# Attention layer followed by a top-two mixture of experts with normalisation

A Trainium2 kernel in raw Bass, and a series of changes to it. Each change is traced through the code, then its result is given.

The kernel runs attention over head groups, then projects the result, adds the residual, normalises and routes each token to two of eight experts. Routed rows are scattered by DMA into expert regions of `slots_x`; for each of 39 slot tiles the Tensor engine applies the two expert matrices, with operands split into a rounded part and a remainder, while the Scalar and Vector engines round, rectify, square and scale. GPSIMD loads and splits expert weights into three rotating block groups, then gathers the two expert rows of every token from `slots_y` and accumulates them onto `x1`. Sixteen output tiles are normalised in the batches of `END_BATCHES` and stored by the sync engine. Every engine has its own instruction stream, and explicit semaphore counts order the engines' accesses to shared buffers.

## The inputs

The reference program's inputs, by name, type and shape:

~~~text
L0_attn_x: float32 [4, 512, 512]
L0_attn_Wq: float32 [512, 2048]
L0_attn_Wk: float32 [512, 2048]
L0_attn_Wv: float32 [512, 2048]
L0_attn_Wproj: float32 [2048, 512]
L0_attn_q_rms_w: float32 [128]
L0_attn_k_rms_w: float32 [128]
L0_attn_subln_w: float32 [128]
L0_ffn_w_router: float32 [512, 8]
L0_ffn_w_fc: float32 [8, 512, 512]
L0_ffn_w_proj: float32 [8, 512, 512]
~~~

## The kernel

This version passes the check below. Parts that the changes do not touch are left out, as marked.

~~~python
from contextlib import ExitStack
import numpy as np
import concourse.bass as bass
from concourse import mybir
dt = mybir.dt
F32, F32R = dt.float32, dt.float32r
ALU = mybir.AluOpType
ACT = mybir.ActivationFunctionType
AX = mybir.AxisListType
P = 128
B, T, C = 4, 512, 512
H, D = 16, 128
EPS = 1e-5
NT = B * T // P
TB = T // P
CT = C // P
HG = 4
NHG = H // HG
GW = HG * D
MASKED = 1e30
GROUP_SLOPE = 2.0 ** (-HG / 2)
E = 8
F = 512
FT = F // P
SLOT_TILES = 2 * NT + E - 1
REGION_TILES = NT + 1
SPARE_TILE = E * REGION_TILES
CLEAR_STEPS = NT - 3
CLEARED = SLOT_TILES // CLEAR_STEPS
EARLY_PADS = 3
WHOLE = 2.0 ** 23
HALF_TILE = (P - 1) / (2.0 * P)
WB = 24
RAW = 8
W_ROUNDS = NHG * CT
YB = 4
def proj_block(s):
    return (s % 3) * CT + s // 3 if s < 3 * CT else s
def expert_block(e):
    return (CT + FT) * ((e + 2) % 3)
def one(ap):
    return ap.rearrange("p o c -> p (o c)")
def rows_of(ap):
    return ap.rearrange("o p c -> (o p) c")
def attention_phase(nc, sem, x_t, w_all, qk_w, consts, y_scratch, ident, w_raw, w_hi, w_lo, early_loaded, subln_d, subln, yn):
# ... lines 46 to 48 left out
    with ctx:
        def sb(name, shape, dtype=F32):
            return ctx.enter_context(nc.sbuf_tensor(name, shape, dtype))
# ... lines 52 to 80 left out
        def ps(name):
            return ctx.enter_context(nc.psum_tensor(name, [P, GW], F32))
# ... lines 83 to 107 left out
        def w_block(group_parity, m, c):
            return group_parity * 3 * CT + m * CT + c
        def raw_block(it, m):
            return ((it + 1) % 2) * CT + m
        FIRST = ((1, 0), (0, CT), (2, 0))
        last_it = its - 1
        @block.sync
        def _(sp):
# ... lines 116 to 131 left out
            sp.wait_ge(w_ready, CT)
            sp.dma_start(w_raw[:, 0:CT, :], first[2]).then_inc(w_first[2], 16)
            for n in (2, 3):
                sp.wait_ge(x_ready, n - 1)
                sp.dma_start(x_raw[:, n % 2, :], x_t[n]).then_inc(x_loaded[n % 2], 16)
            def body(it, last):
# ... lines 138 to 140 left out
                for i in range(TB):
                    if last and i == 1:
                        sp.wait_ge(w_ready, last_it * 3 + 3 * CT)
                        sp.wait_ge(y_stored[1], 16 * (((NHG - 1) * NT + 1) // 2 + 2))
                        sp.dma_start(w_raw[:, CT:2 * CT, :], y_of_tile[0]).then_inc(early_loaded, 16)
                    if not last:
                        sp.wait_ge(x_ready, it * TB + i + 3)
# ... lines 148 to 158 left out
        def _(act):
            def square(out, src, projected, count, done):
                if projected is not None:
                    act.wait_ge(projected, count)
                nc.scalar.activation(out[:, :, 0:D], src[:, :].rearrange("p (h d) -> p h d", h=HG), ACT.Square,
                                     scale=float(D) ** -0.5).then_inc(done, 1)
            def round_x(parity, loaded):
                act.wait_ge(x_loaded[parity], loaded)
                nc.scalar.activation(x_hi[:, parity, :], x_raw[:, parity, :], ACT.Copy).then_inc(x_rounded, 1)
            def round_k(parity, i, count):
                act.wait_ge(k_turned, count)
                nc.scalar.activation(
                    kt_hi[:, bass.ds(parity, 1), :, i * P:(i + 1) * P].rearrange("p a h t -> p (a h) t"),
                    kt_ps[:, :].rearrange("p (h t) -> p h t", h=HG), ACT.Copy).then_inc(k_rounded, 1)
            def round_q(i, count):
                act.wait_ge(q_turned, count)
                out = qt_first if i == 0 else qt_hi[:, :, :]
                nc.scalar.activation(out, qt_ps[:, :].rearrange("p (h t) -> p h t", h=HG),
                                     ACT.Copy, scale=q_scale[:, 0:1]).then_inc(q_rounded, 1)
            def keep_v(parity, i, count):
                act.wait_ge(v_projected, count)
                nc.scalar.activation(one(vs[:, bass.ds(parity, 1), i, :]), v_ps[:, :], ACT.Copy)\
                    .then_inc(v_ready, 1)
# ... lines 182 to 190 left out
            for sq in (ksq, qsq):
                nc.scalar.activation(sq[:, :, D], half[:, :], ACT.Copy, scale=-2 * EPS).then_inc(set_up, 1)
            round_x(0, 16)
            round_first(*FIRST[0])
# ... lines 195 to 206 left out
            def body(it, last):
                for i in range(TB):
# ... lines 209 to 218 left out
                    def keep_prob_t(h):
                        act.wait_ge(probs_turned, n * HG + h + 1)
                        nc.scalar.activation(prob_t[:, 0:width], prob_ps[:, 0:width], ACT.Copy)\
                            .then_inc(prob_t_ready, 1)
# ... lines 223 to 232 left out
                    if i < 3:
                        act.wait_ge(w_loaded, it * 16 + 16)
                        nc.scalar.activation(
                            one(w_hi[:, bass.ds(w_block((it // CT + 1) % 2, i, it % CT), 1), :]),
                            one(w_raw[:, bass.ds(raw_block(it, i), 1), :]), ACT.Copy).then_inc(w_rounded, 1)
                    softmax(2)
                    if ahead:
# ... lines 240 to 255 left out
        def _(pool):
            def rstd(ms, r, summed, ready, count):
                pool.wait_ge(summed, count)
                nc.gpsimd.tensor_tensor(r, ms, half[:, :], ALU.pow).then_inc(ready, 1)
            def rstd_y(count):
                rstd(y_ms, y_r, y_summed, y_rstd, count)
            def rstd_kq(count):
                rstd(k_ms, k_r, k_summed, k_rstd, count)
                rstd(q_ms, q_r, q_summed, q_rstd, count)
            def body(it, last):
                for i in range(TB):
                    rstd_y(it * TB + i + 1)
                    if not (last and i == TB - 1):
                        rstd_kq(it * TB + i + 2)
# ... lines 270 to 276 left out
        def _(dve):
            def heads(ap):
                return ap.rearrange("p (h d) -> p h d", h=HG)
            def row_means(sq, ms, squared, count, done):
                dve.wait_ge(squared, count)
                nc.vector.tensor_reduce(ms, sq[:, :, :], AX.X, ALU.add).then_inc(done, 1)
            def normalise(out, src, r, ready, count, done):
                dve.wait_ge(ready, count)
                nc.vector.tensor_tensor(heads(out), heads(src[:, :]),
                                        r.unsqueeze(2).to_broadcast([P, HG, D]), ALU.mult).then_inc(done, 1)
            def split_x(parity, count):
                dve.wait_ge(x_rounded, count)
                nc.vector.tensor_tensor(x_lo[:, parity, :], x_raw[:, parity, :], x_hi[:, parity, :],
                                        ALU.subtract).then_inc(x_ready, 1)
            def split_q(i, count):
                dve.wait_ge(q_rounded, count)
# ... lines 293 to 298 left out
            def keep_first_k(count):
                dve.wait_ge(k_rounded, count)
                nc.vector.tensor_copy(kt_first[:, :, :].rearrange("p h t -> p (h t)"), kt_ps[:, :]).then_inc(k_first_kept, 1)
            def split_k(parity, i, count):
                dve.wait_ge(k_rounded, count)
                hi, lo = (t[:, bass.ds(parity, 1), :, i * P:(i + 1) * P].rearrange("p a h t -> p (a h) t")
                          for t in (kt_hi, kt_lo))
                nc.vector.tensor_tensor(lo, kt_ps[:, :].rearrange("p (h t) -> p h t", h=HG), hi, ALU.subtract)\
                    .then_inc(k_ready, 1)
# ... lines 308 to 310 left out
            def split_first(s, m, at):
                for c in range(CT):
                    dve.wait_ge(w_rounded, s * CT + c + 1)
                    blk = w_block(0, m, c)
                    nc.vector.tensor_tensor(w_lo[:, blk, :], w_raw[:, at + c, :], w_hi[:, blk, :],
                                            ALU.subtract).then_inc(w_ready, 1)
            split_x(0, 1)
            split_first(0, *FIRST[0])
            split_first(1, *FIRST[1])
            dve.wait_ge(const_loaded, 64)
            nc.vector.tensor_tensor(q_scale[:, :], qkw[:, 0:1], qkw[:, 1:2], ALU.mult).then_inc(scale_set, 1)
            dve.wait_ge(scale_set, 1)
            nc.vector.tensor_scalar(q_scale[:, :], q_scale[:, :], -float(D) ** -0.5, None, ALU.mult)\
# ... lines 324 to 347 left out
            def body(hg, b, last):
                it = hg * B + b
                for i in range(TB):
# ... lines 351 to 354 left out
                    def logits(h):
                        dve.wait_ge(scored, n * HG + h + 1)
                        dve.nop(nofuse=True)
                        nc.vector.tensor_tensor_reduce(
                            out=logit[:, 0:width], in0=score_ps[:, 0:width],
                            in1=bias[:, h, T - width:T], scale=1.0, scalar=3e38,
                            op0=ALU.add, op1=ALU.min, accum_out=least[:, h:h + 1]).then_inc(logits_ready, 1)
                    logits(0)
                    row_means(ysq, y_ms, y_squared, n + 1, y_summed)
# ... lines 364 to 383 left out
                    if i < 3:
                        dve.wait_ge(w_rounded, it * 3 + 3 * CT + i + 1)
                        blk = w_block((hg + 1) % 2, i, b)
                        nc.vector.tensor_tensor(
                            one(w_lo[:, bass.ds(blk, 1), :]), one(w_raw[:, bass.ds(raw_block(it, i), 1), :]),
                            one(w_hi[:, bass.ds(blk, 1), :]), ALU.subtract).then_inc(w_ready, 1)
            set_biases()
            with dve.Fori(0, NHG - 1) as hg:
# ... lines 392 to 401 left out
        def _(pe):
            def project(out, m, x_buf, parity, first=0, last=3 * CT):
                for s in range(first, last):
                    c, part = divmod(s, 3)
# ... lines 406 to 409 left out
            def turn(out, src, done):
                for h in range(HG):
                    mm = nc.tensor.transpose(out[:, h * P:(h + 1) * P], src[:, h * D:(h + 1) * D], ident[:, :])
                mm.then_inc(done, 1)
# ... lines 414 to 497 left out
    def wait_for_y(engine):
        engine.wait_ge(y_stored[0], 16 * (its * TB // 2 + 2))
        engine.wait_ge(y_stored[1], 16 * (its * TB // 2 + 1))
    return wait_for_y
def token_steps(engine, step):
# ... lines 503 to 507 left out
    for s in (NT - 2, NT - 1):
        step(s, s % 2, s // 2)
def s_between(s, first, last):
    return first <= s <= last if isinstance(s, int) else first <= 2 and last >= NT - 3
def before_step(s, limit):
    return isinstance(s, int) and s < limit
def mixture_phase(nc, sem, y_scratch, w_last, subln, early_loaded, wait_for_y, x_d, w_router, route_consts, w_experts,
# ... lines 515 to 518 left out
    with ctx:
        def sb(name, shape, dtype=F32):
            return ctx.enter_context(nc.sbuf_tensor(name, shape, dtype))
# ... lines 522 to 563 left out
        def ps(name):
            return ctx.enter_context(nc.psum_tensor(name, [P, C], F32))
# ... lines 566 to 591 left out
        LAST = NHG - 1
        def tile_of(tiles, t):
            return tiles[t] if isinstance(t, int) else rows_of(tiles[bass.ds(t, 1), :, :])
        def route_sync(sp):
            def load_y(t, b):
                src = y_tiles[t] if isinstance(t, int) else \
                    y_tiles[bass.ds(t, 1), :, :, :].rearrange("o p g c -> (o p) g c")
                sp.dma_start(y_raw[:, b, :, :], src).then_inc(y_loaded[b], 16)
            def load_x(t, b):
                sp.dma_start(x_nat[:, b, :], tile_of(x_tiles, t)).then_inc(x_loaded[b], 16)
            sp.dma_start(w_raw[:, 0:CT, :], w_last).then_inc(wp_loaded, 16)
            load_y(1, 1)
            load_x(0, 0)
# ... lines 605 to 609 left out
            def step(s, b, h):
# ... lines 611 to 619 left out
                if s_between(s, 1, CLEAR_STEPS):
                    dst = y_slots[:, (s - 1) * CLEARED:s * CLEARED, :] if isinstance(s, int) else \
                        y_slots[:, bass.ds((s - 1) * CLEARED, CLEARED), :]
                    sp.dma_start(dst, zeros[:, :].unsqueeze(1).to_broadcast([P, CLEARED, C])).then_inc(y_cleared, 16)
            sp.wait_ge(set_up, 5)
            sp.dma_start(slots_g.rearrange("(p k) o -> p (k o)", p=P), zeros[:, 0:SPARE_TILE + 1]).then_inc(g_cleared, 16)
# ... lines 626 to 631 left out
            def round_y(g, count):
                act.wait_ge(y_turned, count)
                nc.scalar.activation(yt_hi[:, g, :], turn_ps[g][:, :], ACT.Copy, scale=subln[:, 0:1])\
                    .then_inc(yt_rounded, 1)
            def keep_x1(t, b):
                act.wait_ge(x1_turned, t + 1)
                nc.scalar.activation(x1_t[:, :], x1_ps[:, :], ACT.Copy).then_inc(x1_t_ready, 1)
                out = x1[:, t, :] if isinstance(t, int) else one(x1[:, bass.ds(t, 1), :])
                nc.scalar.activation(out, x1_now[:, b, :], ACT.Copy).then_inc(x1_kept, 1)
            def second_weight(t, b):
                act.wait_ge(gap_ready, t + 1)
                act.wait_ge(gates_ready, t + 1)
                src = gap[:, t:t + 1] if isinstance(t, int) else gap[:, bass.ds(t, 1)]
                nc.scalar.activation(second[:, b:b + 1], src, ACT.Exp).then_inc(second_ready, 1)
# ... lines 646 to 664 left out
        def route_gpsimd(pool):
            def load_expert(m):
                part = slice(expert_block(0) + m * CT, expert_block(0) + (m + 1) * CT)
                src = w_experts[0, :, m * CT * F:(m + 1) * CT * F].rearrange("p (c f) -> p c f", c=CT)
                pool.dma_start(w_hi[:, part, :], src).then_inc(we_loaded[m], 16)
                pool.dma_start(w_raw[:, (1 - m) * CT:(2 - m) * CT, :], src).then_inc(we_loaded[m], 16)
            def split_expert(m):
                pool.wait_ge(we_loaded[m], 32)
                for c in range(CT):
                    blk = expert_block(0) + m * CT + c
                    nc.gpsimd.tensor_tensor(w_lo[:, blk, :], w_raw[:, (1 - m) * CT + c, :], w_hi[:, blk, :],
                                            ALU.subtract).then_inc(we_split, 1)
            pool.wait_ge(y_turned, NHG)
            load_expert(0)
            pool.wait_ge(wp_ready, HG)
            load_expert(1)
            def inverse_std(t):
                pool.wait_ge(var_ready, t + 1)
                nc.gpsimd.tensor_tensor(var_eps[:, :], mean_var[:, 1:2], eps[:, :], ALU.add).then_inc(var_biased, 1)
                pool.wait_ge(var_biased, t + 1)
                nc.gpsimd.tensor_tensor(rstd[:, :], var_eps[:, :], half[:, :], ALU.pow).then_inc(rstd_ready, 1)
            def dispatch(t, b):
                pool.wait_ge(slots_ready, t + 1)
                pool.nop(nofuse=True)
                for j in range(2):
                    pool.indirect_dma_start(slots_x, bass.IndirectOffsetOnAxis(ap=slot_now[:, b, j:j + 1], axis=0),
                                            x1_now[:, b, :], None).then_inc(dispatched[b], 16)
            def send_gates(t, b):
                pool.wait_ge(gates_ready, t + 3)
                pool.nop(nofuse=True)
                for j in range(2):
                    pool.indirect_dma_start(slots_g, bass.IndirectOffsetOnAxis(ap=slot_now[:, b, j:j + 1], axis=0),
                                            gate_now[:, b, j:j + 1], None).then_inc(gates_sent[b], 16)
            def step(s, b, h):
                if not before_step(s, 1):
# ... lines 700 to 703 left out
                if isinstance(s, int) and s == NT - 2:
                    pool.wait_ge(we_split, CT + FT)
                    pool.dma_start(w_raw[:, :, :].rearrange("p s f -> p (s f)"), w_experts[1])\
                        .then_inc(raw_loaded, 16)
                if not before_step(s, 2):
                    dispatch(s - 2, b)
# ... lines 710 to 718 left out
        def route_vector(dve):
            def split_y(g, count):
                dve.wait_ge(yt_rounded, count)
                nc.vector.scalar_tensor_tensor(yt_lo[:, g, :], turn_ps[g][:, :], subln[:, 0:1],
                                               yt_hi[:, g, :], ALU.mult, ALU.subtract).then_inc(yt_ready, 1)
            def add_residual(t, b, loaded):
                dve.wait_ge(projected, t + 1)
                dve.wait_ge(x_loaded[b], loaded)
                nc.vector.tensor_tensor(res[:, :], out_ps[b][:, :], x_nat[:, b, :], ALU.add).then_inc(summed, 1)
                dve.wait_ge(summed, t + 1)
                nc.vector.bn_stats(stats[:, :], res[:, :]).then_inc(stats_done, 1)
# ... lines 730 to 732 left out
            def layernorm(t, b, sent):
# ... lines 734 to 739 left out
                nc.vector.tensor_scalar(x1_now[:, b, :], res[:, :], mean_var[:, 0:1], rstd[:, 0:1],
                                        ALU.subtract, ALU.mult).then_inc(x1_ready, 1)
            def choose(t):
                dve.wait_ge(routed, t + 1)
# ... lines 744 to 750 left out
                out = gap[:, t:t + 1] if isinstance(t, int) else gap[:, bass.ds(t, 1)]
                nc.vector.tensor_tensor(out, best[:, 1:2], best[:, 0:1], ALU.subtract).then_inc(gap_ready, 1)
                dve.wait_ge(best_placed, t + 1)
                nc.vector.tensor_copy(choice[:, :], best_at[:, 0:2]).then_inc(chosen, 1)
# ... lines 755 to 758 left out
                dve.wait_ge(taken_set, t + 1)
                nc.vector.tensor_tensor(both[:, :], taken[:, 0, :], taken[:, 1, :], ALU.add).then_inc(both_ready, 1)
            def gates(t, b):
                dve.wait_ge(second_ready, t + 1)
                nc.vector.tensor_scalar(either[:, :], second[:, b:b + 1], 1.0, None, ALU.add).then_inc(either_ready, 1)
                dve.wait_ge(either_ready, t + 1)
                nc.vector.reciprocal(gate_now[:, b, 0:1], either[:, :]).then_inc(first_share, 1)
# ... lines 766 to 768 left out
            def place(t, b, sent):
                dve.wait_ge(ranked, t + 1)
                dve.wait_ge(run_ready, t + 1)
                nc.vector.tensor_tensor(next_slot[:, :], rank_ps, run[:, :], ALU.add).then_inc(next_ready, 1)
                nc.vector.tensor_tensor(run[:, :], total_ps, run[:, :], ALU.add).then_inc(run_ready, 1)
                dve.wait_ge(next_ready, t + 1)
                nc.vector.tensor_tensor(pick[:, :, :], taken[:, :, :],
                                        next_slot[:, :].unsqueeze(1).to_broadcast([P, 2, E]), ALU.mult)\
                    .then_inc(picked, 1)
                dve.wait_ge(picked, t + 1)
                nc.vector.tensor_reduce(slot_f[:, :], pick[:, :, :], AX.X, ALU.add).then_inc(slot_summed, 1)
                dve.wait_ge(slot_summed, t + 1)
                dve.wait_ge(gates_sent[b], sent)
# ... lines 782 to 789 left out
                def then(op):
                    steps[0] += 1
                    op.then_inc(table_step, 1)
                    dve.wait_ge(table_step, steps[0])
# ... lines 794 to 823 left out
            for h in range(HG):
                dve.wait_ge(wp_rounded, h + 1)
                blk = proj_block(LAST * HG + h)
                nc.vector.tensor_tensor(w_lo[:, blk, :], w_raw[:, h, :], w_hi[:, blk, :],
                                        ALU.subtract).then_inc(wp_ready, 1)
            def step(s, b, h):
                turning = not (isinstance(s, int) and s == NT - 1)
# ... lines 831 to 861 left out
            def turn_y(src, g):
                for h in range(HG):
                    mm = nc.tensor.transpose(turn_ps[g][:, h * P:(h + 1) * P],
                                             src[:, h * P:(h + 1) * P], ident[:, :])
                mm.then_inc(y_turned, 1)
# ... lines 867 to 874 left out
            def turn_x1(t, b):
                pe.wait_ge(x1_ready, t + 1)
                for c in range(CT):
                    mm = nc.tensor.transpose(x1_ps[:, c * P:(c + 1) * P], x1_now[:, b, c * P:(c + 1) * P], ident[:, :])
                mm.then_inc(x1_turned, 1)
# ... lines 880 to 885 left out
            def rank(t):
                pe.wait_ge(both_ready, t + 1)
                nc.tensor.matmul(rank_ps, before_b[:, :], both[:, :], start=True, stop=True)
                nc.tensor.matmul(total_ps, ones_b[:, :], both[:, :], start=True, stop=True).then_inc(ranked, 1)
# ... lines 890 to 918 left out
        WT = CT + FT
        gs = sb("gs", [P, YB])
        beyond = sb("beyond", [P, 2 * NT, E - 1])
        shrink = sb("shrink", [P, E - 1])
        shift = sb("shift", [P, 2 * NT])
        place_y = sb("place_y", [P, 2 * NT])
        slot_y = sb("slot_y", [P, 2, NT], dt.uint32)
        negative = sb("negative", [P, P], F32R)
        due_f = sb("due_f", [P, NT, 2])
        due = sb("due", [P, 2, NT], dt.int32)
        xs, hid, yo = y_raw[:, 0, 0:2, :], y_raw[:, 0, 2:4, :], y_raw[:, 1, :, :]
        xt_hi, ht_hi = yt_hi[:, 0:2, :], yt_hi[:, 2:4, :]
        xt_lo, ht_lo = yt_lo[:, 0:2, :], yt_lo[:, 2:4, :]
        relu = x_nat[:, 0, :]
        end_stats = sb("stats3", [P, NT, 6])
        end_mean_var = sb("mean_var3", [P, NT, 2])
        end_var = sb("var_eps3", [P, NT])
        RB, GB = 4, 8
        END_BATCHES = ((0, 4), (4, 8), (8, 12), (12, 14), (14, 16))
        end_half = sb("half3", [P, RB])
        end_rstd = sb("rstd3", [P, NT])
        xt_ps, h_ps = turn_ps[0:2], turn_ps[2:4]
        ht_ps, ye_ps = [out_ps[0], x1_ps], [out_ps[1], router_ps]
        end_set_up = sem("e_set_up")
        table_done = sem("slot_step")
        slots_known = sem("slots_known")
        g_loaded = [sem(f"g_loaded{y}") for y in range(YB)]
        we_cast = sem("we_loaded")
        xs_loaded = [sem("xs_loaded0"), sem("xs_loaded1")]
        xs_turned, xt_rounded, xt_ready = sem("xs_turned"), sem("xt_rounded"), sem("xt_ready")
        up_done, relu_done, hid_ready = sem("up_done"), sem("relu_done"), sem("hid_ready")
        hid_turned, ht_rounded, ht_ready = sem("hid_turned"), sem("ht_rounded"), sem("ht_ready")
        down_done, yo_ready = sem("down_done"), sem("yo_ready")
        negative_set, x_rest, hid_rest = sem("negative_set"), sem("x_rest"), sem("hid_rest")
        yo_stored = [sem(f"yo_stored{y}") for y in range(YB)]
        second_gathered = [sem(f"second_gathered{t}") for t in range(GB)]
        first_gathered, end_stats_done = [sem("first_gathered0"), sem("first_gathered1")], sem("e_stats_done")
        end_var_ready, end_var_biased, end_rstd_ready = sem("e_var_ready"), sem("e_var_biased"), sem("e_rstd_ready")
        fin_ready = sem("fin_ready")
        fin_stored = sem("fin_stored")
        g_slots = slots_g.rearrange("(k p) c -> k p c", p=P)
        y_slot = slots_y.rearrange("(k p) c -> k p c", p=P)
        out_tiles = out_d.rearrange("(t p) c -> t p c", p=P)
        LOOPED = (SLOT_TILES - 4) // YB
        ALONE = SLOT_TILES - 3
        def slot_steps(engine, slot_step):
            with engine.Fori(0, LOOPED) as quad:
                for y in range(YB):
                    slot_step(quad * YB + y, y % 2, quad * 2 + y // 2, y, quad)
            for k in range(YB * LOOPED, SLOT_TILES):
                slot_step(k, k % 2, k // 2, k % YB, k // YB)
        def alone(k):
            return isinstance(k, int) and k >= ALONE
        def more(k, ahead):
            return (k if isinstance(k, int) else YB * LOOPED - 1) + ahead < SLOT_TILES
        def slots_sync(sp):
            for y in range(YB):
                sp.nop(nofuse=True).then_inc(yo_stored[y], 16)
            def tile_at(k):
                return sp.value_load(from_tile[0:1, k:k + 1] if isinstance(k, int) else from_tile[0:1, bass.ds(k, 1)],
                                     min_val=0, max_val=SPARE_TILE)
            def load_rows(at, b):
                sp.dma_start(xs[:, b, :], rows_of(x_slots[bass.ds(at, 1), :, :])).then_inc(xs_loaded[b], 16)
            def load_gates(at, y):
                sp.dma_start(gs[:, y:y + 1], rows_of(g_slots[bass.ds(at, 1), :, :])).then_inc(g_loaded[y], 16)
# ... lines 984 to 988 left out
                    sp.wait_ge(padded[k], 16)
                else:
                    sp.wait_ge(padded[EARLY_PADS], 16 * (E - EARLY_PADS + 1))
                at = tile_at(k)
                if k >= 2:
                    sp.wait_ge(xs_turned, k - 1)
                load_rows(at, k % 2)
                if k == 1:
                    for e in range(EARLY_PADS, E):
                        pad(sp, e)
            for b in range(2):
                sp.wait_ge(gates_sent[b], 32 * (NT // 2))
            for k in range(YB):
                load_gates(tile_at(k), k)
            def slot_step(k, b, h, y, q):
                if more(k, 4):
                    at = tile_at(k + 4)
                if more(k, 4):
                    sp.wait_ge(xs_turned, k + 3)
                    sp.nop(nofuse=True)
                    load_rows(at, b)
                sp.wait_ge(yo_ready, k + 1)
                sp.nop(nofuse=True)
                out = y_slot[k] if isinstance(k, int) else rows_of(y_slot[bass.ds(k, 1), :, :])
                sp.dma_start(out, yo[:, y, :]).then_inc(yo_stored[y], 16)
                if more(k, 4):
                    load_gates(at, y)
            sp.wait_ge(y_cleared, 16 * CLEAR_STEPS)
            slot_steps(sp, slot_step)
            for t in range(NT):
                sp.wait_ge(fin_ready, t + 1)
                sp.dma_start(out_tiles[t], x1[:, t, :]).then_inc(fin_stored, 16)
            sp.wait_ge(fin_stored, 16 * NT)
        def slots_gpsimd(pool):
            def load_and_split(e, end):
                blk = expert_block(e)
                src = w_experts[e] if isinstance(e, int) else rows_of(w_experts[bass.ds(e, 1), :, :])
                if not (isinstance(e, int) and e == 1):
                    pool.dma_start(w_raw[:, :, :].rearrange("p s f -> p (s f)"), src).then_inc(raw_loaded, 16)
                if end is not None:
                    pool.wait_ge(down_done, end)
                    pool.nop(nofuse=True)
                hi = w_hi[:, blk:blk + WT, :] if isinstance(e, int) else w_hi[:, bass.ds(blk, WT), :]
                pool.dma_start(hi.rearrange("p s f -> p (s f)"), src).then_inc(we_cast, 16)
                pool.wait_ge(raw_loaded, 16 * e)
                pool.wait_ge(we_cast, 16 * e)
                for s in range(WT):
                    hi, lo = (w[:, blk + s, :] if isinstance(e, int) else one(w[:, bass.ds(blk + s, 1), :])
                              for w in (w_hi, w_lo))
                    nc.gpsimd.tensor_tensor(lo, w_raw[:, s, :], hi, ALU.subtract).then_inc(we_split, 1)
                pool.wait_ge(we_split, WT * e + WT)
            for b in range(2):
                pool.wait_ge(xs_loaded[b], 16)
            for e in (1, 2):
                load_and_split(e, None)
            pool.wait_ge(tables_known, 1)
            with pool.Fori(3, E) as e:
                end = pool.value_load(end_i[0:1, bass.ds(e - 3, 1)], min_val=1, max_val=SLOT_TILES)
                load_and_split(e, end)
            def rows_stored(j, t):
                end = pool.value_load(due[0:1, j, t:t + 1], min_val=1, max_val=SLOT_TILES)
                for y in range(YB):
                    pool.wait_ge(yo_stored[y], (end + (YB - 1 - y)) // YB * 16 + 16)
                pool.nop(nofuse=True)
            def gather(t, j, done):
                pool.indirect_dma_start(x1[:, t, :], None, slots_y,
                                        bass.IndirectOffsetOnAxis(ap=slot_y[:, j, t:t + 1], axis=0),
                                        compute_op=ALU.add).then_inc(done, 16)
            def end_inverse_std(first, last):
                pool.wait_ge(end_var_biased, last)
                nc.gpsimd.tensor_tensor(end_rstd[:, first:last], end_var[:, first:last], end_half[:, 0:last - first],
                                        ALU.pow).then_inc(end_rstd_ready, last - first)
            pool.wait_ge(slots_known, 2)
            pool.wait_ge(x1_kept, NT)
            pool.wait_ge(end_set_up, 1)
            for t in range(NT):
                if t % 2 == 0:
                    rows_stored(0, t + 1)
                gather(t, 0, first_gathered[t // GB])
            for t in range(NT):
                if t % 2 == 0:
                    rows_stored(1, t + 1)
                if t % GB == 0:
                    pool.wait_ge(first_gathered[t // GB], 16 * GB)
                if t >= GB:
                    pool.wait_ge(second_gathered[t - GB], 16)
                gather(t, 1, second_gathered[t % GB])
                for first, last in END_BATCHES:
                    if t == last + 2:
                        end_inverse_std(first, last)
            end_inverse_std(NT - 4, NT - 2)
            end_inverse_std(NT - 2, NT)
        def slots_scalar(act):
            act.nop(nofuse=True).then_inc(hid_ready, 1)
            nc.scalar.activation(negative[:, :], ident[:, :], ACT.Copy, scale=-1.0).then_inc(negative_set, 1)
            def round_x(b, count):
                act.wait_ge(xs_turned, count)
                nc.scalar.activation(xt_hi[:, b, :], xt_ps[b][:, :], ACT.Copy).then_inc(xt_rounded, 1)
            def rectify(b, k):
                act.wait_ge(up_done, k + 1)
                act.wait_ge(hid_ready, k + 1)
                nc.scalar.activation(relu[:, :], h_ps[b][:, :], ACT.Relu).then_inc(relu_done, 1)
            round_x(0, 1)
            rectify(0, 0)
            round_x(1, 2)
            def slot_step(k, b, h, y, q):
                act.wait_ge(hid_turned, k + 1)
                nc.scalar.activation(ht_hi[:, b, :], ht_ps[b][:, :], ACT.Copy).then_inc(ht_rounded, 1)
                if alone(k):
                    act.wait_ge(hid_rest, k - ALONE + 1)
                    nc.scalar.activation(ht_lo[:, b, :], ht_ps[b][:, :], ACT.Copy).then_inc(ht_ready, 1)
                if more(k, 1):
                    rectify(1 - b, k + 1)
                    if alone(k):
                        act.wait_ge(relu_done, k + 2)
                        nc.scalar.activation(hid[:, 1 - b, :], relu[:, :], ACT.Square).then_inc(hid_ready, 1)
                if more(k, 2):
                    round_x(b, k + 3)
                    if alone(k):
                        act.wait_ge(x_rest, k - ALONE + 1)
                        nc.scalar.activation(xt_lo[:, b, :], xt_ps[b][:, :], ACT.Copy).then_inc(xt_ready, 1)
                act.wait_ge(down_done, k + 1)
                act.wait_ge(yo_stored[y], q * 16 + 16)
                act.wait_ge(g_loaded[y], q * 16 + 16)
                nc.scalar.activation(yo[:, y, :], ye_ps[b][:, :], ACT.Copy, scale=gs[:, y:y + 1]).then_inc(yo_ready, 1)
            slot_steps(act, slot_step)
        def slots_vector(dve):
            steps = [0]
            def then(op):
                steps[0] += 1
                op.then_inc(table_done, 1)
                dve.wait_ge(table_done, steps[0])
            nc.vector.memset(end_half[:, :], -0.5).then_inc(end_set_up, 1)
            all_slots = slot[:, :, :].rearrange("p t j -> p (t j)")
            then(nc.vector.tensor_tensor(beyond[:, :, :], all_slots.unsqueeze(2).to_broadcast([P, 2 * NT, E - 1]),
                                         bases[:, 1:E].unsqueeze(1)
                                         .to_broadcast([P, 2 * NT, E - 1]), ALU.is_gt))
            then(nc.vector.tensor_scalar(shrink[:, :], n_tiles[:, 0:E - 1], -float(REGION_TILES), float(P),
                                         ALU.add, ALU.mult))
            then(nc.vector.tensor_tensor(beyond[:, :, :], beyond[:, :, :],
                                         shrink[:, :].unsqueeze(1).to_broadcast([P, 2 * NT, E - 1]), ALU.mult))
            then(nc.vector.tensor_reduce(shift[:, :], beyond[:, :, :], AX.X, ALU.add))
# ... lines 1131 to 1142 left out
            def split_x(b, count):
                dve.wait_ge(xt_rounded, count)
                nc.vector.tensor_tensor(xt_lo[:, b, :], xt_ps[b][:, :], xt_hi[:, b, :], ALU.subtract)\
                    .then_inc(xt_ready, 1)
            def square(b, count):
                dve.wait_ge(relu_done, count)
                nc.vector.tensor_tensor(hid[:, b, :], relu[:, :], relu[:, :], ALU.mult).then_inc(hid_ready, 1)
            split_x(0, 1)
            square(0, 1)
            split_x(1, 2)
            def slot_step(k, b, h, y, q):
                if alone(k):
                    return
                dve.wait_ge(ht_rounded, k + 1)
                nc.vector.tensor_tensor(ht_lo[:, b, :], ht_ps[b][:, :], ht_hi[:, b, :], ALU.subtract)\
                    .then_inc(ht_ready, 1)
                if more(k, 1):
                    square(1 - b, k + 2)
                if more(k, 2):
                    split_x(b, k + 3)
            slot_steps(dve, slot_step)
            def aggregate(t):
                dve.wait_ge(end_stats_done, t + 1)
                nc.vector.bn_aggr(end_mean_var[:, t, :], end_stats[:, t, :]).then_inc(end_var_ready, 1)
            def bias_variance(first, last):
                dve.wait_ge(end_var_ready, last)
                nc.vector.tensor_scalar(end_var[:, first:last], end_mean_var[:, first:last, 1], EPS, None, ALU.add)\
                    .then_inc(end_var_biased, last - first)
            def normalise_rows(first, last):
                dve.wait_ge(end_rstd_ready, last)
                for t in range(first, last):
                    nc.vector.tensor_scalar(x1[:, t, :], x1[:, t, :], end_mean_var[:, t, 0:1], end_rstd[:, t:t + 1],
                                            ALU.subtract, ALU.mult).then_inc(fin_ready, 1)
            for t in range(NT):
                dve.wait_ge(second_gathered[t % GB], 16 * (t // GB + 1))
                nc.vector.bn_stats(end_stats[:, t, :], x1[:, t, :]).then_inc(end_stats_done, 1)
                if t >= 1:
                    aggregate(t - 1)
                for first, last in END_BATCHES:
                    if t == last:
                        bias_variance(first, last)
                    if t == last + 3:
                        normalise_rows(first, last)
            aggregate(NT - 1)
            bias_variance(NT - 2, NT)
            normalise_rows(NT - 4, NT - 2)
            normalise_rows(NT - 2, NT)
        def slots_tensor(pe):
            def turn_x(b, loaded):
                pe.wait_ge(xs_loaded[b], loaded)
                for c in range(CT):
                    mm = nc.tensor.transpose(xt_ps[b][:, c * P:(c + 1) * P], xs[:, b, c * P:(c + 1) * P], ident[:, :])
                mm.then_inc(xs_turned, 1)
            def turn_remainder(out, src, hi, b, rounded, count, done):
                pe.wait_ge(rounded, count)
                for c in range(CT):
                    nc.tensor.matmul(out[:, c * P:(c + 1) * P], src[:, b, c * P:(c + 1) * P], ident[:, :],
                                     start=(c == 0), stop=False)
                nc.tensor.matmul(out[:, :], negative[:, :], hi[:, b, :], start=False, stop=True).then_inc(done, 1)
            def times(out, b, hi, lo, first_block, between=None):
                for c in range(CT):
                    if c == CT // 2 and between is not None:
                        between()
                    for part in range(3):
                        a = (hi, hi, lo)[part][:, b, c * P:(c + 1) * P]
                        w = one((w_hi, w_lo, w_hi)[part][:, bass.ds(first_block + c, 1), :])
                        mm = nc.tensor.matmul(out[:, :], a, w, start=(c == part == 0), stop=(c == CT - 1 and part == 2))
                return mm
            def load_owner(k):
                at = owner[0:1, k:k + 1] if isinstance(k, int) else owner[0:1, bass.ds(k, 1)]
                return pe.value_load(at, min_val=0, max_val=E - 1)
            def up(b, e, count, between=None):
                pe.wait_ge(xt_ready, count)
                pe.wait_ge(we_split, WT * e + WT)
                times(h_ps[b], b, xt_hi, xt_lo, expert_block(e), between).then_inc(up_done, 1)
            pe.wait_ge(tables_known, 1)
            turn_x(0, 16)
            up(0, load_owner(0), 1)
            turn_x(1, 16)
            def slot_step(k, b, h, y, q):
                pe.wait_ge(hid_ready, k + 2)
                for c in range(FT):
                    mm = nc.tensor.transpose(ht_ps[b][:, c * P:(c + 1) * P], hid[:, b, c * P:(c + 1) * P], ident[:, :])
                mm.then_inc(hid_turned, 1)
                hid_remainder, x_remainder = None, None
                if alone(k):
                    if k == ALONE:
                        pe.wait_ge(negative_set, 1)
                    def hid_remainder():
                        turn_remainder(ht_ps[b], hid, ht_hi, b, ht_rounded, k + 1, hid_rest)
                    def x_remainder():
                        turn_remainder(xt_ps[b], xs, xt_hi, b, xt_rounded, k + 3, x_rest)
                if more(k, 1):
                    up(1 - b, load_owner(k + 1), k + 2, hid_remainder)
                elif alone(k):
                    hid_remainder()
                if more(k, 2):
                    turn_x(b, h * 16 + 32)
                e = load_owner(k)
                pe.wait_ge(ht_ready, k + 1)
                times(ye_ps[b], b, ht_hi, ht_lo, expert_block(e) + CT, x_remainder if more(k, 2) else None)\
                    .then_inc(down_done, 1)
            slot_steps(pe, slot_step)
        block = ctx.enter_context(nc.Block())
        @block.sync
        def _(sp):
            route_sync(sp)
            slots_sync(sp)
        @block.scalar
        def _(act):
            route_scalar(act)
            slots_scalar(act)
        @block.gpsimd
        def _(pool):
            route_gpsimd(pool)
            slots_gpsimd(pool)
        @block.vector
        def _(dve):
            route_vector(dve)
            slots_vector(dve)
        @block.tensor
        def _(pe):
            route_tensor(pe)
            slots_tensor(pe)
def build(nc, a, out_d):
    y_scratch = nc.dram_tensor("y_scratch", [NHG * NT + 1, P, GW], F32).ap()
    slots_x = nc.dram_tensor("slots_x", [(SPARE_TILE + 1) * P, C], F32).ap()
    slots_g = nc.dram_tensor("slots_g", [(SPARE_TILE + 1) * P, 1], F32).ap()
    slots_y = nc.dram_tensor("slots_y", [SLOT_TILES * P, C], F32).ap()
    ctx = ExitStack()
    with ctx:
        def sem(name):
            return ctx.enter_context(nc.semaphore(name))
        def sb(name, shape, dtype=F32):
            return ctx.enter_context(nc.sbuf_tensor(name, shape, dtype))
# ... lines 1278 to 1291 left out
        def pad(engine, e):
            at = engine.value_load(run_i[0:1, e:e + 1], min_val=0, max_val=(SPARE_TILE - 1) * P)
            engine.dma_start(slots_x[bass.ds(at, P), :], zeros[:, :]).then_inc(padded[min(e, EARLY_PADS)], 16)
# ... lines 1295 to 1314 left out
    def rows(v):
        return np.ascontiguousarray(np.broadcast_to(np.asarray(v, np.float32).reshape(1, -1), (P, np.size(v))))
# ... lines 1317 to 1338 left out
def kernel(**inputs):
# ... lines 1340 to 1343 left out
    aps = {n: nc.dram_tensor(f"in_{n}", v.shape, F32, kind="ExternalInput").ap() for n, v in arrays.items()}
    out_d = nc.dram_tensor("out", [B * T, C], F32, kind="ExternalOutput").ap()
# ... lines 1346 to 1349 left out
~~~

## The check

Each version is built for the chip and then run in the instruction-level simulator with its race detector on. The run must end, and the outputs must be finite and agree with the reference within bounds. A version can fail by a data race (a PSUM bank conflict among them), a semaphore race, a deadlock, NaN or inf, wrong values, a read of memory that it has not written, or a refusal by the build. The simulator fills memory that was never written with NaN and refuses most reads of bytes that still belong to an earlier tile.

## Change 1, to the kernel above

~~~diff
--- before.py
+++ after.py
@@ -934,8 +934,10 @@
         end_mean_var = sb("mean_var3", [P, NT, 2])
         end_var = sb("var_eps3", [P, NT])
         RB, GB = 4, 8
-        END_BATCHES = ((0, 4), (4, 8), (8, 12), (12, 14), (14, 16))
-        end_half = sb("half3", [P, RB])
+        END_BATCHES = ((0, GB), (GB, GB + RB), (GB + RB, NT))
+        ACT_TILES = tuple(range(GB, NT, 2))
+        end_half = sb("half3", [P, GB])
+        minus_mean = sb("minus_mean", [P, NT])
         end_rstd = sb("rstd3", [P, NT])
         xt_ps, h_ps = turn_ps[0:2], turn_ps[2:4]
         ht_ps, ye_ps = [out_ps[0], x1_ps], [out_ps[1], router_ps]
@@ -954,7 +956,8 @@
         second_gathered = [sem(f"second_gathered{t}") for t in range(GB)]
         first_gathered, end_stats_done = [sem("first_gathered0"), sem("first_gathered1")], sem("e_stats_done")
         end_var_ready, end_var_biased, end_rstd_ready = sem("e_var_ready"), sem("e_var_biased"), sem("e_rstd_ready")
-        fin_ready = sem("fin_ready")
+        rows_summed = sem("rows_summed")
+        mean_ready, fin_ready, fin_scaled = sem("mean_ready"), sem("fin_ready"), sem("fin_scaled")
         fin_stored = sem("fin_stored")
         g_slots = slots_g.rearrange("(k p) c -> k p c", p=P)
         y_slot = slots_y.rearrange("(k p) c -> k p c", p=P)
@@ -1016,7 +1019,10 @@
             sp.wait_ge(y_cleared, 16 * CLEAR_STEPS)
             slot_steps(sp, slot_step)
             for t in range(NT):
-                sp.wait_ge(fin_ready, t + 1)
+                if t in ACT_TILES:
+                    sp.wait_ge(fin_scaled, (t - GB) // 2 + 1)
+                else:
+                    sp.wait_ge(fin_ready, t + 1 if t < GB else GB + (t - GB + 1) // 2)
                 sp.dma_start(out_tiles[t], x1[:, t, :]).then_inc(fin_stored, 16)
             sp.wait_ge(fin_stored, 16 * NT)
         def slots_gpsimd(pool):
@@ -1062,22 +1068,24 @@
             pool.wait_ge(x1_kept, NT)
             pool.wait_ge(end_set_up, 1)
             for t in range(NT):
-                if t % 2 == 0:
-                    rows_stored(0, t + 1)
+                rows_stored(0, t)
                 gather(t, 0, first_gathered[t // GB])
             for t in range(NT):
-                if t % 2 == 0:
-                    rows_stored(1, t + 1)
+                rows_stored(1, t)
                 if t % GB == 0:
                     pool.wait_ge(first_gathered[t // GB], 16 * GB)
                 if t >= GB:
                     pool.wait_ge(second_gathered[t - GB], 16)
-                gather(t, 1, second_gathered[t % GB])
-                for first, last in END_BATCHES:
-                    if t == last + 2:
-                        end_inverse_std(first, last)
-            end_inverse_std(NT - 4, NT - 2)
-            end_inverse_std(NT - 2, NT)
+                if t < GB:
+                    gather(t, 1, second_gathered[t])
+                else:
+                    pool.indirect_dma_start(w_raw[:, t - GB, :], None, slots_y,
+                                            bass.IndirectOffsetOnAxis(ap=slot_y[:, 1, t:t + 1], axis=0))\
+                        .then_inc(second_gathered[t - GB], 16)
+                if t == NT - 3:
+                    end_inverse_std(*END_BATCHES[0])
+            end_inverse_std(*END_BATCHES[1])
+            end_inverse_std(*END_BATCHES[2])
         def slots_scalar(act):
             act.nop(nofuse=True).then_inc(hid_ready, 1)
             nc.scalar.activation(negative[:, :], ident[:, :], ACT.Copy, scale=-1.0).then_inc(negative_set, 1)
@@ -1112,6 +1120,10 @@
                 act.wait_ge(g_loaded[y], q * 16 + 16)
                 nc.scalar.activation(yo[:, y, :], ye_ps[b][:, :], ACT.Copy, scale=gs[:, y:y + 1]).then_inc(yo_ready, 1)
             slot_steps(act, slot_step)
+            for t in ACT_TILES:
+                act.wait_ge(mean_ready, t - GB + 1)
+                nc.scalar.activation(x1[:, t, :], x1[:, t, :], ACT.Identity, scale=end_rstd[:, t:t + 1],
+                                     bias=minus_mean[:, t:t + 1]).then_inc(fin_scaled, 1)
         def slots_vector(dve):
             steps = [0]
             def then(op):
@@ -1168,11 +1180,11 @@
                 dve.wait_ge(end_var_ready, last)
                 nc.vector.tensor_scalar(end_var[:, first:last], end_mean_var[:, first:last, 1], EPS, None, ALU.add)\
                     .then_inc(end_var_biased, last - first)
-            def normalise_rows(first, last):
+            def scale_mean(first, last):
                 dve.wait_ge(end_rstd_ready, last)
-                for t in range(first, last):
-                    nc.vector.tensor_scalar(x1[:, t, :], x1[:, t, :], end_mean_var[:, t, 0:1], end_rstd[:, t:t + 1],
-                                            ALU.subtract, ALU.mult).then_inc(fin_ready, 1)
+                nc.vector.scalar_tensor_tensor(minus_mean[:, first:last], end_mean_var[:, first:last, 0], -1.0,
+                                               end_rstd[:, first:last], ALU.mult, ALU.mult)\
+                    .then_inc(mean_ready, last - first)
             for t in range(NT):
                 dve.wait_ge(second_gathered[t % GB], 16 * (t // GB + 1))
                 nc.vector.bn_stats(end_stats[:, t, :], x1[:, t, :]).then_inc(end_stats_done, 1)
@@ -1181,12 +1193,12 @@
                 for first, last in END_BATCHES:
                     if t == last:
                         bias_variance(first, last)
-                    if t == last + 3:
-                        normalise_rows(first, last)
+                    if t == last + 2:
+                        scale_mean(first, last)
             aggregate(NT - 1)
             bias_variance(NT - 2, NT)
-            normalise_rows(NT - 4, NT - 2)
-            normalise_rows(NT - 2, NT)
+            scale_mean(NT - 4, NT - 2)
+            scale_mean(NT - 2, NT)
         def slots_tensor(pe):
             def turn_x(b, loaded):
                 pe.wait_ge(xs_loaded[b], loaded)
~~~

The change regroups `END_BATCHES`, gathers the second rows of later tiles into `w_raw`, replaces `normalise_rows` with `scale_mean`, and has the Scalar engine normalise `ACT_TILES`. Two things are to be checked: whether `fin_ready` and `fin_scaled` reach every count that the sync engine awaits before storing `x1`, and whether the rows gathered into `w_raw` are added to `x1` before `bn_stats` reads it.

Sync's output loop starts by awaiting `fin_ready` 1. The diff deletes `normalise_rows`, which supplied the 16 increments, and `scale_mean` raises `mean_ready` instead, so sync stalls at its first store; `fin_scaled` would get its 4. In the Vector loop, the wait on `second_gathered[t % GB]` is followed directly by `bn_stats` on `x1[:, t, :]`, so for t = 8 to 15 the rows in `w_raw` are not added. Both are faults, yet neither holds back the Scalar engine.

After `slot_steps`, Scalar takes t = 8: it awaits `mean_ready` 1 and reads column 8 of `minus_mean`. Vector calls `scale_mean(0, 8)` at t = 10, writing columns 0 to 7 and lifting `mean_ready` to 8. That already satisfies all four Scalar waits, 1, 3, 5 and 7.

Column 8 is written by `scale_mean(8, 12)` at t = 14, and no wait places Scalar's read behind it. This is a data race on `minus_mean`. Sync's stall becomes a deadlock only once no engine can advance, so the race comes first.

Verdict: it fails with a data race.

Result: the version failed with a data race.

~~~text
RaceCondition: Single-core race (core 0)
READ(minus_mean) without proper synchronization with prior op WRITE(minus_mean) which is DVE instruction #1751, but this READ is only synchronized with DVE instructions through #1741.
Prior Instruction I-6105 : DVE TensorScalarPtr out=[dt.float32@minus_mean_set+8:[[16, 128], [1, 4]]] in=[dt.float32@mean_var3_set+16:[[32, 128], [2, 4]], -1, dt.float32@rstd3_set+8:[[16, 128], [1, 4]]] op0=AluOpType.mult reverse0=False op1=AluOpType.mult reverse1=False apply_transpose=False is_tensor_scalar_addr=False is_scalar_tensor_tensor=True is_tensor_tensor_scan=False negate_second_output=False  update:S[mean_ready]+=4
[cut]
~~~

## Change 2, to the kernel above

~~~diff
--- before.py
+++ after.py
@@ -934,8 +934,10 @@
         end_mean_var = sb("mean_var3", [P, NT, 2])
         end_var = sb("var_eps3", [P, NT])
         RB, GB = 4, 8
-        END_BATCHES = ((0, 4), (4, 8), (8, 12), (12, 14), (14, 16))
-        end_half = sb("half3", [P, RB])
+        END_BATCHES = ((0, GB), (GB, GB + RB), (GB + RB, NT))
+        ACT_TILES = tuple(range(GB, NT, 2))
+        end_half = sb("half3", [P, GB])
+        minus_mean = sb("minus_mean", [P, NT])
         end_rstd = sb("rstd3", [P, NT])
         xt_ps, h_ps = turn_ps[0:2], turn_ps[2:4]
         ht_ps, ye_ps = [out_ps[0], x1_ps], [out_ps[1], router_ps]
@@ -954,7 +956,8 @@
         second_gathered = [sem(f"second_gathered{t}") for t in range(GB)]
         first_gathered, end_stats_done = [sem("first_gathered0"), sem("first_gathered1")], sem("e_stats_done")
         end_var_ready, end_var_biased, end_rstd_ready = sem("e_var_ready"), sem("e_var_biased"), sem("e_rstd_ready")
-        fin_ready = sem("fin_ready")
+        rows_summed = sem("rows_summed")
+        mean_ready, fin_ready, fin_scaled = sem("mean_ready"), sem("fin_ready"), sem("fin_scaled")
         fin_stored = sem("fin_stored")
         g_slots = slots_g.rearrange("(k p) c -> k p c", p=P)
         y_slot = slots_y.rearrange("(k p) c -> k p c", p=P)
@@ -1016,7 +1019,10 @@
             sp.wait_ge(y_cleared, 16 * CLEAR_STEPS)
             slot_steps(sp, slot_step)
             for t in range(NT):
-                sp.wait_ge(fin_ready, t + 1)
+                if t in ACT_TILES:
+                    sp.wait_ge(fin_scaled, (t - GB) // 2 + 1)
+                else:
+                    sp.wait_ge(fin_ready, t + 1 if t < GB else GB + (t - GB + 1) // 2)
                 sp.dma_start(out_tiles[t], x1[:, t, :]).then_inc(fin_stored, 16)
             sp.wait_ge(fin_stored, 16 * NT)
         def slots_gpsimd(pool):
@@ -1062,22 +1068,24 @@
             pool.wait_ge(x1_kept, NT)
             pool.wait_ge(end_set_up, 1)
             for t in range(NT):
-                if t % 2 == 0:
-                    rows_stored(0, t + 1)
+                rows_stored(0, t)
                 gather(t, 0, first_gathered[t // GB])
             for t in range(NT):
-                if t % 2 == 0:
-                    rows_stored(1, t + 1)
+                rows_stored(1, t)
                 if t % GB == 0:
                     pool.wait_ge(first_gathered[t // GB], 16 * GB)
                 if t >= GB:
                     pool.wait_ge(second_gathered[t - GB], 16)
-                gather(t, 1, second_gathered[t % GB])
-                for first, last in END_BATCHES:
-                    if t == last + 2:
-                        end_inverse_std(first, last)
-            end_inverse_std(NT - 4, NT - 2)
-            end_inverse_std(NT - 2, NT)
+                if t < GB:
+                    gather(t, 1, second_gathered[t])
+                else:
+                    pool.indirect_dma_start(w_raw[:, t - GB, :], None, slots_y,
+                                            bass.IndirectOffsetOnAxis(ap=slot_y[:, 1, t:t + 1], axis=0))\
+                        .then_inc(second_gathered[t - GB], 16)
+                if t == NT - 3:
+                    end_inverse_std(*END_BATCHES[0])
+            end_inverse_std(*END_BATCHES[1])
+            end_inverse_std(*END_BATCHES[2])
         def slots_scalar(act):
             act.nop(nofuse=True).then_inc(hid_ready, 1)
             nc.scalar.activation(negative[:, :], ident[:, :], ACT.Copy, scale=-1.0).then_inc(negative_set, 1)
@@ -1112,6 +1120,10 @@
                 act.wait_ge(g_loaded[y], q * 16 + 16)
                 nc.scalar.activation(yo[:, y, :], ye_ps[b][:, :], ACT.Copy, scale=gs[:, y:y + 1]).then_inc(yo_ready, 1)
             slot_steps(act, slot_step)
+            for t in ACT_TILES:
+                act.wait_ge(mean_ready, t - GB + 1)
+                nc.scalar.activation(x1[:, t, :], x1[:, t, :], ACT.Identity, scale=end_rstd[:, t:t + 1],
+                                     bias=minus_mean[:, t:t + 1]).then_inc(fin_scaled, 1)
         def slots_vector(dve):
             steps = [0]
             def then(op):
@@ -1168,25 +1180,41 @@
                 dve.wait_ge(end_var_ready, last)
                 nc.vector.tensor_scalar(end_var[:, first:last], end_mean_var[:, first:last, 1], EPS, None, ALU.add)\
                     .then_inc(end_var_biased, last - first)
-            def normalise_rows(first, last):
+            def scale_mean(first, last):
                 dve.wait_ge(end_rstd_ready, last)
-                for t in range(first, last):
+                nc.vector.scalar_tensor_tensor(minus_mean[:, first:last], end_mean_var[:, first:last, 0], -1.0,
+                                               end_rstd[:, first:last], ALU.mult, ALU.mult)\
+                    .then_inc(mean_ready, last - first)
+            def normalise_rows(tiles):
+                for t in tiles:
                     nc.vector.tensor_scalar(x1[:, t, :], x1[:, t, :], end_mean_var[:, t, 0:1], end_rstd[:, t:t + 1],
                                             ALU.subtract, ALU.mult).then_inc(fin_ready, 1)
             for t in range(NT):
+                if t == NT - 2:
+                    dve.wait_ge(end_rstd_ready, GB)
+                    normalise_rows(range(0, 4))
+                if t == NT - 1:
+                    normalise_rows(range(4, 6))
                 dve.wait_ge(second_gathered[t % GB], 16 * (t // GB + 1))
+                if t >= GB:
+                    if t == GB:
+                        dve.wait_ge(first_gathered[1], 16 * GB)
+                    nc.vector.tensor_tensor(x1[:, t, :], x1[:, t, :], w_raw[:, t - GB, :], ALU.add)\
+                        .then_inc(rows_summed, 1)
+                    dve.wait_ge(rows_summed, t - GB + 1)
                 nc.vector.bn_stats(end_stats[:, t, :], x1[:, t, :]).then_inc(end_stats_done, 1)
                 if t >= 1:
                     aggregate(t - 1)
                 for first, last in END_BATCHES:
                     if t == last:
                         bias_variance(first, last)
-                    if t == last + 3:
-                        normalise_rows(first, last)
             aggregate(NT - 1)
-            bias_variance(NT - 2, NT)
-            normalise_rows(NT - 4, NT - 2)
-            normalise_rows(NT - 2, NT)
+            bias_variance(*END_BATCHES[2])
+            normalise_rows(range(6, GB))
+            scale_mean(*END_BATCHES[1])
+            normalise_rows((GB + 1, GB + 3))
+            scale_mean(*END_BATCHES[2])
+            normalise_rows((GB + 5, GB + 7))
         def slots_tensor(pe):
             def turn_x(b, loaded):
                 pe.wait_ge(xs_loaded[b], loaded)
~~~

The change gathers the second rows of later tiles into `w_raw`, adds them to `x1` on the Vector engine, and splits the final normalisation between the Vector and Scalar engines. Two things are to be checked: whether `w_raw` has no pending reader when each gather writes it, and whether the `fin_ready` and `fin_scaled` counts awaited by the sync engine match the order in which tiles are normalised.

`load_and_split` ends with `pool.wait_ge(we_split, WT * e + WT)`, which is 64 for expert 7, so GPSIMD's last read of `w_raw` is complete before a gather is issued. Those expert loads had already replaced all eight blocks. Gather t writes block t − 8 for t = 8 to 15, each block once. Its semaphore holds 16 from tile t − 8, which GPSIMD awaits first; Vector awaits 32 before adding the block. No reader is pending at a write, and each add sees landed rows. Its `x1` tile holds the first rows too, since Vector awaits `first_gathered[1]` 128 at t = 8.

Vector normalises tiles 0–3 at t = 14, 4–5 at t = 15, then 6–7, 9, 11, 13 and 15, giving `fin_ready` 1 to 12 in that order. Sync awaits t + 1 for tiles 0–7 and 8 + (t − 7) // 2 for odd ones: 9, 10, 11, 12. Scalar takes tiles 8, 10, 12, 14 and sync awaits `fin_scaled` 1 to 4.

Both queues are strict FIFO (the Trainium skill, "PSUM — Partial Sum Buffer"), so each count names its tile. Scalar's `mean_ready` waits 1 and 3 need the first batch of four; 5 and 7 need the second.

Verdict: it passes the check.

Result: the version passed the check.

## Change 3, on top of change 2

~~~diff
--- before.py
+++ after.py
@@ -934,9 +934,10 @@
         end_mean_var = sb("mean_var3", [P, NT, 2])
         end_var = sb("var_eps3", [P, NT])
         RB, GB = 4, 8
-        END_BATCHES = ((0, GB), (GB, GB + RB), (GB + RB, NT))
+        END_BATCHES = ((0, 4), (4, 8), (8, 12), (12, 16))
         ACT_TILES = tuple(range(GB, NT, 2))
-        end_half = sb("half3", [P, GB])
+        POOL_TILES = (6, 7)
+        end_half = sb("half3", [P, RB])
         minus_mean = sb("minus_mean", [P, NT])
         end_rstd = sb("rstd3", [P, NT])
         xt_ps, h_ps = turn_ps[0:2], turn_ps[2:4]
@@ -958,6 +959,7 @@
         end_var_ready, end_var_biased, end_rstd_ready = sem("e_var_ready"), sem("e_var_biased"), sem("e_rstd_ready")
         rows_summed = sem("rows_summed")
         mean_ready, fin_ready, fin_scaled = sem("mean_ready"), sem("fin_ready"), sem("fin_scaled")
+        fin_pooled = sem("fin_pooled")
         fin_stored = sem("fin_stored")
         g_slots = slots_g.rearrange("(k p) c -> k p c", p=P)
         y_slot = slots_y.rearrange("(k p) c -> k p c", p=P)
@@ -1004,6 +1006,8 @@
             for k in range(YB):
                 load_gates(tile_at(k), k)
             def slot_step(k, b, h, y, q):
+                if alone(k):
+                    return
                 if more(k, 4):
                     at = tile_at(k + 4)
                 if more(k, 4):
@@ -1021,8 +1025,10 @@
             for t in range(NT):
                 if t in ACT_TILES:
                     sp.wait_ge(fin_scaled, (t - GB) // 2 + 1)
+                elif t in POOL_TILES:
+                    sp.wait_ge(fin_pooled, t - POOL_TILES[0] + 1)
                 else:
-                    sp.wait_ge(fin_ready, t + 1 if t < GB else GB + (t - GB + 1) // 2)
+                    sp.wait_ge(fin_ready, t + 1 if t < GB else GB - 2 + (t - GB + 1) // 2)
                 sp.dma_start(out_tiles[t], x1[:, t, :]).then_inc(fin_stored, 16)
             sp.wait_ge(fin_stored, 16 * NT)
         def slots_gpsimd(pool):
@@ -1082,10 +1088,16 @@
                     pool.indirect_dma_start(w_raw[:, t - GB, :], None, slots_y,
                                             bass.IndirectOffsetOnAxis(ap=slot_y[:, 1, t:t + 1], axis=0))\
                         .then_inc(second_gathered[t - GB], 16)
+                if t == GB + 1:
+                    end_inverse_std(*END_BATCHES[0])
                 if t == NT - 3:
-                    end_inverse_std(*END_BATCHES[0])
-            end_inverse_std(*END_BATCHES[1])
+                    end_inverse_std(*END_BATCHES[1])
             end_inverse_std(*END_BATCHES[2])
+            pool.wait_ge(end_rstd_ready, GB)
+            for t in POOL_TILES:
+                nc.gpsimd.tensor_scalar(x1[:, t, :], x1[:, t, :], end_mean_var[:, t, 0:1], end_rstd[:, t:t + 1],
+                                        ALU.subtract, ALU.mult).then_inc(fin_pooled, 1)
+            end_inverse_std(*END_BATCHES[3])
         def slots_scalar(act):
             act.nop(nofuse=True).then_inc(hid_ready, 1)
             nc.scalar.activation(negative[:, :], ident[:, :], ACT.Copy, scale=-1.0).then_inc(negative_set, 1)
@@ -1119,11 +1131,18 @@
                 act.wait_ge(yo_stored[y], q * 16 + 16)
                 act.wait_ge(g_loaded[y], q * 16 + 16)
                 nc.scalar.activation(yo[:, y, :], ye_ps[b][:, :], ACT.Copy, scale=gs[:, y:y + 1]).then_inc(yo_ready, 1)
+                if alone(k):
+                    if k == ALONE:
+                        act.wait_ge(y_cleared, 16 * CLEAR_STEPS)
+                    act.wait_ge(yo_ready, k + 1)
+                    act.dma_start(y_slot[k], yo[:, y, :]).then_inc(yo_stored[y], 16)
             slot_steps(act, slot_step)
             for t in ACT_TILES:
                 act.wait_ge(mean_ready, t - GB + 1)
                 nc.scalar.activation(x1[:, t, :], x1[:, t, :], ACT.Identity, scale=end_rstd[:, t:t + 1],
                                      bias=minus_mean[:, t:t + 1]).then_inc(fin_scaled, 1)
+            for k in range(ALONE, SLOT_TILES):
+                act.wait_ge(yo_stored[k % YB], 16 * (k // YB + 2))
         def slots_vector(dve):
             steps = [0]
             def then(op):
@@ -1190,11 +1209,9 @@
                     nc.vector.tensor_scalar(x1[:, t, :], x1[:, t, :], end_mean_var[:, t, 0:1], end_rstd[:, t:t + 1],
                                             ALU.subtract, ALU.mult).then_inc(fin_ready, 1)
             for t in range(NT):
-                if t == NT - 2:
-                    dve.wait_ge(end_rstd_ready, GB)
-                    normalise_rows(range(0, 4))
-                if t == NT - 1:
-                    normalise_rows(range(4, 6))
+                if t == NT - 5:
+                    dve.wait_ge(end_rstd_ready, RB)
+                    normalise_rows(range(0, RB))
                 dve.wait_ge(second_gathered[t % GB], 16 * (t // GB + 1))
                 if t >= GB:
                     if t == GB:
@@ -1209,11 +1226,12 @@
                     if t == last:
                         bias_variance(first, last)
             aggregate(NT - 1)
-            bias_variance(*END_BATCHES[2])
-            normalise_rows(range(6, GB))
-            scale_mean(*END_BATCHES[1])
+            bias_variance(*END_BATCHES[3])
+            dve.wait_ge(end_rstd_ready, GB)
+            normalise_rows(range(RB, RB + 2))
+            scale_mean(*END_BATCHES[2])
             normalise_rows((GB + 1, GB + 3))
-            scale_mean(*END_BATCHES[2])
+            scale_mean(*END_BATCHES[3])
             normalise_rows((GB + 5, GB + 7))
         def slots_tensor(pe):
             def turn_x(b, loaded):
~~~

The change moves the last three `yo` stores to the Scalar engine's queue, uses four-tile `END_BATCHES`, and normalises `POOL_TILES` on GPSIMD. Two things are to be checked: whether the `yo_stored` counts still identify completed stores now that two queues raise them, and whether GPSIMD's `end_rstd_ready` wait ensures that `end_rstd`, `end_mean_var` and `x1` are final for `POOL_TILES`.

`ALONE` is 36, so Scalar stores slots 36, 37 and 38 through `yo` buffers 0, 1 and 2. Sync's nop and nine stores bring each `yo_stored[y]` to 160. Before filling `yo` for these slots Scalar awaits q·16 + 16 = 160 with q = 9, so sync's stores on that semaphore are complete before Scalar issues its own. Two stores never share a count in flight, and 176 means Scalar's has landed. `rows_stored` asks for 176, 176, 176 and 160 when `end` is 39, and Scalar's closing waits are 16·(9 + 2) = 176.

GPSIMD raises `end_rstd_ready` by 4 for each of batches (0, 4), (4, 8) and (8, 12), in strict FIFO order (the Trainium skill, "PSUM — Partial Sum Buffer"), so 8 covers columns 4 to 7. Batch (4, 8) awaited `end_var_biased` 8, which Vector raises after `end_var_ready` 8.

Those aggregates follow `bn_stats` on gathered tiles 6 and 7, so `end_mean_var` and `x1` are final there. Vector normalises 0–5 and odd tiles from 9, leaving 6 and 7 to GPSIMD; `fin_pooled` 1 and 2 match.

Verdict: it passes the check.

Result: the version passed the check.

## Change 4, to the kernel above

~~~diff
--- before.py
+++ after.py
@@ -1025,12 +1025,12 @@
                 src = w_experts[e] if isinstance(e, int) else rows_of(w_experts[bass.ds(e, 1), :, :])
                 if not (isinstance(e, int) and e == 1):
                     pool.dma_start(w_raw[:, :, :].rearrange("p s f -> p (s f)"), src).then_inc(raw_loaded, 16)
+                pool.wait_ge(raw_loaded, 16 * e)
                 if end is not None:
                     pool.wait_ge(down_done, end)
                     pool.nop(nofuse=True)
                 hi = w_hi[:, blk:blk + WT, :] if isinstance(e, int) else w_hi[:, bass.ds(blk, WT), :]
                 pool.dma_start(hi.rearrange("p s f -> p (s f)"), src).then_inc(we_cast, 16)
-                pool.wait_ge(raw_loaded, 16 * e)
                 pool.wait_ge(we_cast, 16 * e)
                 for s in range(WT):
                     hi, lo = (w[:, blk + s, :] if isinstance(e, int) else one(w[:, bass.ds(blk + s, 1), :])
@@ -1181,7 +1181,7 @@
                 for first, last in END_BATCHES:
                     if t == last:
                         bias_variance(first, last)
-                    if t == last + 3:
+                    if t == last + 2:
                         normalise_rows(first, last)
             aggregate(NT - 1)
             bias_variance(NT - 2, NT)
~~~

The change moves GPSIMD's `raw_loaded` wait in `load_and_split` ahead of the `down_done` wait and the `w_hi` DMA, and calls `normalise_rows` one tile earlier in the Vector engine's loop. Two things are to be checked: whether the earlier `end_rstd_ready` wait can always be met by `end_inverse_std` without a circular wait, and whether `w_hi` is still overwritten only after `down_done` reaches `end`.

Vector runs `bias_variance` at t = 4, 8 and 12, raising `end_var_biased` to 4, 8 and 12. `normalise_rows` now awaits `end_rstd_ready` 4, 8 and 12 at t = 6, 10 and 14. GPSIMD calls `end_inverse_std` at its own t = 6, 10 and 14, after issuing gather t, and needs only those `end_var_biased` counts. Vector reaches them with gathers 4, 8 and 12, all issued earlier. At t = 14 Vector waits ahead of `bias_variance(12, 14)`, but GPSIMD's batch (8, 12) needs 12, not 14. Ends 14 and 16 give t = 16 and 18, outside the loop, so the tail calls remain single. No circle forms.

`pool.wait_ge(down_done, end)` still stands ahead of the DMA into `w_hi`. The moved wait counts a load already issued, whose completion awaits no semaphore, so it only delays. Experts 3 to 7 read `end_i` at e − 3, and `expert_block(e)` equals `expert_block(e - 3)`, the blocks being replaced. Experts 1 and 2 use blocks 0–7 and 8–15, apart from expert 0's 16–23. Both load waits still precede the subtraction.

Verdict: it passes the check.

Result: the version passed the check.
